# Residual dynamic filtering, gating, ternary convolution and spatial attention on image pairs

A Trainium2 kernel in raw Bass, and a series of changes to it. Each change is traced through the code, then its result is given.

Each of four groups puts two 64-channel images on 128 partitions and passes them through a per-pixel dynamic filter, a sigmoid gate, a thresholded convolution and spatial self-attention, each added into `xw`. Attention runs in seven blocks of 448 queries; a block takes 25 key steps in which the tensor engine makes scores, the scalar engine writes exponentials into the five slots of `Pb`, and the vector and pool engines sum them into `accD` and `accP`. While one block runs, the score maxima of the next are formed in PSUM tiles, reduced by the vector engine and appended to `Qa` as extra rows. Denominators, reciprocals and `finish` for a block run inside the block that follows it or, for a group's last block, after that block. Every engine has its own instruction stream, and counting semaphores, several with a nonzero starting count, order all the buffers.

## The inputs

The reference program's inputs, by name, type and shape:

~~~text
x: float32 [8, 64, 56, 56]
L0_conv_w1: float32 [12, 64]
L0_conv_b1: float32 [12]
L0_conv_w2: float32 [576, 12]
L0_conv_b2: float32 [576]
L0_conv_ws: float32 [9, 64]
L0_conv_bs: float32 [9]
L0_conv_fn_std: float32 [576]
L1_conv_Wq: float32 [8, 64]
L1_conv_bq: float32 [8]
L1_conv_Wk: float32 [8, 64]
L1_conv_bk: float32 [8]
L1_conv_Wv: float32 [64, 64]
L1_conv_bv: float32 [64]
L2_conv_weight: float32 [64, 64, 3, 3]
L2_conv_bias: float32 [64]
L3_conv_q_w: float32 [16, 64]
L3_conv_k_w: float32 [16, 64]
L3_conv_v_w: float32 [64, 64]
~~~

## The kernel

This version passes the check below. Parts that the changes do not touch are left out, as marked.

~~~python
from contextlib import ExitStack
import concourse.bass as bass
from concourse import mybir
F32 = mybir.dt.float32
F32R = mybir.dt.float32r
BF16 = mybir.dt.bfloat16
ALU = mybir.AluOpType
ACT = mybir.ActivationFunctionType
X = mybir.AxisListType.X
ds = bass.ds
B, C, H, W = 8, 64, 56, 56
P = 2 * C
GROUPS = B // 2
HW = H * W
ROWS = 8
CH = ROWS * W
NJ = HW // CH
PW = W + 2
PADDED = PW * (H + 2) + 4
TAPS = 9
MID = 12
CR = 8
DK = 16
GAIN_OVER_K = float(2.0 ** 0.5) / 3
THRESHOLD = 0.05
SP2 = 2 * PW
NSP = H // 2
PART = 2 * TAPS
PITCH = 32
QC = 128
NQ = -(-HW // QC)
KROWS = 6 * DK
BLK = CH // 4
FINISH_STEP = 3
NMAX = 2 * 4 * NJ
PSLOTS = 5
TAP_BANKS = 3
POOL_TAPS = 4
DVE_SUMS = (3, 7, 11, 15, 19, 23, 24)
TURN = 7
TO_ACCP = 5
LAST_MAX_STEP = 21
MAX_BANKS = [(4, 5)[i % 2] if i < 20 else (4, 5, 7)[i % 3] for i in range(NMAX)]
COLS = {}
_at = 0
for _name, _n in (("w1", 2 * MID), ("ws", PART), ("wv", P), ("wk", 2 * CR), ("qk3", 4 * DK), ("wv3", P),
                  ("w2", TAPS * P), ("wq", P), ("conv", TAPS * P)):
    COLS[_name] = (_at, _at + _n)
    _at += _n
WCOLS = _at
VEC = {"b2": (0, 9), "fn": (9, 18), "b1": (18, 19), "bk": (19, 20), "bq": (20, 21), "bv": (21, 22),
       "bc": (22, 23), "bs": (23, 32)}
VCOLS = 32
CST = {"ident": (0, P), "pair": (P, 2 * P), "half": (2 * P, 3 * P), "half8": (3 * P, 4 * P),
       "sel": (4 * P, (4 + TAPS) * P)}
CCOLS = (4 + TAPS) * P
def key_rows(j):
    return min(QC, HW - j * QC)
def pool_sums_upto(j):
    return sum(1 for i in range(max(j, 1) + 1) if i not in DVE_SUMS)
def dve_sums_upto(j):
    return sum(1 for i in range(j + 1) if i in DVE_SUMS)
POOL_SUMS = pool_sums_upto(NQ - 1)
NDVE = len(DVE_SUMS)
def max_bank_used(i):
    return max([k + 1 for k in range(i) if MAX_BANKS[k] == MAX_BANKS[i]], default=0)
def max_tiles_at(j):
    n = LAST_MAX_STEP + 1
    return range(NMAX * min(j, n) // n, NMAX * min(j + 1, n) // n)
def build(nc, x, w1t, b1, w2t, b2, wst, bs, fn, wq, bq, wkt, bk, wvt, bv, wc, bc, q3t, k3t, v3t, cst, out):
    with ExitStack() as ctx:
        def sb(name, shape, dt=F32):
            return ctx.enter_context(nc.sbuf_tensor(name, shape, dt))
        def sem(name):
            return ctx.enter_context(nc.semaphore(name))
# ... lines 76 to 110 left out
        U = sb("U", [P, P])
# ... lines 112 to 115 left out
        VT = sb("VT", [QC, NQ, P])
        Pb = sb("Pb", [QC, PSLOTS, 2, CH])
        flat = Pb[:, :, :, :].rearrange("p a b c -> p (a b c)")
        tneg = flat[:, 0:TAPS * P]
        prod = flat[:, 0:TAPS * CH].rearrange("p (t n) -> p t n", t=TAPS)
        flat = VT[:, :, :].rearrange("p a b -> p (a b)")
        pu = flat[:, 0:3 * CH].rearrange("p (a n) -> p a n", a=3)
        SF = Qa[0:3 * PITCH, 0, :]
        accP = sb("accP", [QC, 2, CH])
        accQ = sb("accQ", [QC, 2, CH])
        accD = sb("accD", [QC, 2, CH])
        att, gated = accP, accD
        nmt = sb("nmt", [BLK, NMAX])
        nm = sb("nm", [BLK, 2, 8])
        mp = sb("mp", [BLK, 8, 3], BF16)
        Osb = sb("Osb", [P, CH])
        Rr = sb("Rr", [P, CH])
        fin = sb("fin", [P, CH])
        PS = ctx.enter_context(nc.psum_tensor("PS", [P, 8, 512], F32))
        small = PS[:, 7, :]
        ACCB = 4
        OB = 6
        sTb = PS[:, 0:NJ, :].bitcast(BF16)
        rowb = PS[:, 7, :].bitcast(BF16)
        def pad_rows(t, r0, n, c0=0):
            return t[:, r0 * PW + c0:(r0 + n) * PW + c0].rearrange("p (r w) -> p r w", w=PW)[:, :, 0:W]
        def pad_rows_at(t, off, n):
            return t[:, ds(off, n * PW)].rearrange("p (r w) -> p r w", w=PW)[:, :, 0:W]
        def rows(ap):
            return ap.rearrange("p (r w) -> p r w", w=W)
        def wcol(name):
            return wz[:, COLS[name][0]:COLS[name][1]]
        def v(name, n=P):
            return vec[0:n, VEC[name][0]:VEC[name][1]]
# ... lines 150 to 225 left out
            def blk(name, a, n, p=cc):
                return wz[p, COLS[name][0] + a:COLS[name][0] + a + n]
# ... lines 228 to 240 left out
        LOADED = 16 * len(loads)
        LINKS = 31
        block = ctx.enter_context(nc.Block())
        @block.sync
        def _(sp):
            sp.dma_start(xin[:, :], x[0]).then_inc(x_loaded, 16)
            sp.sem_inc(stored, 16)
            sp.sem_inc(qk_loaded, 16)
            for first in (ocopy, d_ready, recip, fin_done):
                sp.sem_inc(first, 1)
            sp.wait_ge(zeroed, 1)
            for dst, src in loads:
                sp.dma_start(dst, src).then_inc(w_loaded, 16)
            def spread():
                for h in range(2):
                    for dst, base, order in ((Qa, 2 * DK * h, (0, 0, 1, 0, 2, 1)),
                                             (Ka, 2 * DK * h + DK, (0, 1, 0, 2, 0, 1))):
                        for r, part in enumerate(order):
                            sp.dma_start(dst[DK * r:DK * r + DK, h, :],
                                         parts[base:base + DK, part, :]).then_inc(qk_loaded, 16)
            def store(g):
                with sp.Fori(0, NJ) as s:
                    sp.wait_ge(fin_done, NJ * g + s + 2)
                    sp.dma_start(out[g][:, ds(s * CH, CH)], xw[:, ds(s * CH, CH)]).then_inc(stored, 16)
            def group(g, last):
                sp.wait_ge(part_l, NJ * g + NJ)
                spread()
                if not last:
                    sp.dma_start(xin[:, :], x[g + 1]).then_inc(x_loaded, 16)
                store(g)
            with sp.Fori(0, GROUPS - 1) as g:
                group(g, False)
            group(GROUPS - 1, True)
            sp.wait_ge(stored, 16 * (NJ * GROUPS + 1))
        def low_part(dve, g, j):
            c = slice(j * CH, (j + 1) * CH)
            dve.wait_ge(part_m, NJ * g + j + 1)
            nc.vector.tensor_tensor(parts[:, 2, c], rest[:, j % 2, :], parts[:, 1, c],
                                    ALU.subtract).then_inc(part_l, 1)
        @block.vector
        def _(dve):
            nc.vector.memset(wz[:, :], 0.0)
            nc.vector.memset(vec[:, :], 0.0).then_inc(zeroed, 1)
            nc.vector.memset(xnp[:, :], 0.0)
            nc.vector.memset(xh[:, :].bitcast(F32), 0.0)
            nc.vector.memset(xl[:, :].bitcast(F32), 0.0).then_inc(borders, 1)
            nc.vector.memset(ones[:, :], 1.0)
            nc.vector.memset(sfp[:, :, :, :], 0.0)
            nc.vector.memset(mhalf[:, :], -0.5)
            nc.vector.memset(VT[key_rows(NQ - 1):QC, NQ - 1, :], 0.0)
            nc.vector.memset(phalf[:, :], 0.5)
            nc.vector.memset(Ka[KROWS:KROWS + 3, :, :], 1.0)
            dve.sem_inc(prod_ready, TAP_BANKS)
            dve.sem_inc(mx_free, 1)
            dve.sem_inc(psum_dve, NDVE)
            dve.wait_ge(w_loaded, LOADED)
            nc.vector.tensor_copy(selb[:, :, :], cs[0:3 * PITCH, CST["sel"][0]:CST["sel"][1]]
                                  .rearrange("p (t c) -> p t c", t=TAPS))
            nc.vector.tensor_copy(identb[:, :], identf)
            nc.vector.tensor_scalar(tneg, wcol("conv"), -THRESHOLD, None, ALU.is_lt)
            nc.vector.tensor_scalar(wcol("conv"), wcol("conv"), THRESHOLD, None, ALU.is_gt).then_inc(consts, 1)
            dve.wait_ge(consts, 1)
            nc.vector.tensor_tensor(wt[:, :], wcol("conv"), tneg, ALU.subtract).then_inc(consts, 1)
            with dve.Fori(0, GROUPS) as g:
                n = [0]
                def link(ins):
                    n[0] += 1
                    ins.then_inc(dve_step, 1)
                    dve.wait_ge(dve_step, LINKS * g + n[0])
                def stats(layer, src):
# ... lines 311 to 317 left out
                    nc.vector.scalar_tensor_tensor(out=sq[:, :], in0=dm[:, :], scalar=dm[:, :], in1=mv[:, 1:2],
                                                   op0=ALU.mult, op1=ALU.add).then_inc(gn_sq[layer], 1)
                    dve.wait_ge(gn_pv[layer], g + 1)
                    nc.vector.tensor_scalar(ve[:, :], small[:, 1:2], 1e-5, None, ALU.add).then_inc(gn_ve[layer], 1)
                    dve.wait_ge(gn_rstd[layer], g + 1)
                    nc.vector.scalar_tensor_tensor(out=nb[:, :], in0=small[:, 0:1], scalar=-1.0, in1=rstd[:, :],
# ... lines 324 to 328 left out
                nc.vector.tensor_scalar(y1[:, :], small[0:2 * MID, 2:3], v("b1", 2 * MID), 0.0,
                                        ALU.add, ALU.max).then_inc(y1_ready, 1)
                dve.wait_ge(y_ready, g + 1)
                link(nc.vector.tensor_tensor(yf[:, :], small[:, 8:8 + TAPS], v("b2"), ALU.add))
# ... lines 333 to 339 left out
                link(nc.vector.tensor_scalar(ys[:, 5:6], ys[:, 4:5], 1e-10, None, ALU.add))
                link(nc.vector.reciprocal(ys[:, 0:1], ys[:, 5:6]))
                link(nc.vector.scalar_tensor_tensor(out=cf[:, :], in0=yf[:, :], scalar=ys[:, 0:1], in1=v("fn"),
                                                    op0=ALU.mult, op1=ALU.mult))
                def per_pixel(i):
                    return sfs[:, i, :].unsqueeze(2).to_broadcast([SP2, 2 * NSP, TAPS])
                dve.wait_ge(sfT_ready, g + 1)
                link(nc.vector.tensor_tensor(
                    sf[:, :, :], PS[0:SP2, OB, 0:2 * NSP * TAPS].rearrange("p (n t) -> p n t", t=TAPS),
                    v("bs", SP2).unsqueeze(1).to_broadcast([SP2, 2 * NSP, TAPS]), ALU.add))
                link(nc.vector.reduce_sum(sfs[:, 0, :], sf[:, :, :], X))
                link(nc.vector.tensor_scalar(sfs[:, 1, :], sfs[:, 0, :], 1.0 / TAPS, None, ALU.mult))
# ... lines 352 to 356 left out
                dve.wait_ge(sfsd_ready, g + 1)
                link(nc.vector.tensor_scalar(sfs[:, 0, :], sfs[:, 4, :], 1e-10, None, ALU.add))
                link(nc.vector.reciprocal(sfs[:, 2, :], sfs[:, 0, :]))
                link(nc.vector.scalar_tensor_tensor(out=sf[:, :, :], in0=sf[:, :, :], scalar=GAIN_OVER_K,
                                                    in1=per_pixel(2), op0=ALU.mult, op1=ALU.mult))
                sfv = sf[:, :, :].rearrange("p (n b) t -> p n (b t)", b=2)
                sf2v = sf2[:, :, :].rearrange("p (n b) t -> p n (b t)", b=2)
                link(nc.vector.tensor_copy(sfp[:, :, 0, 0:PART], sfv))
                link(nc.vector.tensor_tensor(sf2v, sfv, sfp[:, :, 0, 0:PART], ALU.subtract))
                link(nc.vector.tensor_copy(sfp[:, :, 1, 0:PART], sf2v))
                nc.vector.tensor_tensor(sfp[:, :, 2, 0:PART], sf2v, sfp[:, :, 1, 0:PART], ALU.subtract).then_inc(sfp_ready, 1)
                def tap(j, t):
                    k = NJ * g + j
                    dve.wait_ge(tap_ready, TAPS * k + t + 1)
                    if t < POOL_TAPS:
                        dve.wait_ge(pool_step, 2 * k + 1)
                    else:
                        dve.wait_ge(accum_ready, k + 1)
                    nc.vector.scalar_tensor_tensor(
                        out=rows(prod[:, t, :]), in0=rows(PS[:, t % TAP_BANKS, 0:CH]), scalar=cf[:, t:t + 1],
                        in1=pad_rows_at(xnp, j * (ROWS * PW) + (t // 3) * PW + t % 3, ROWS),
                        op0=ALU.mult, op1=ALU.mult).then_inc(prod_ready, 1)
                def l0_sum(j):
                    dve.wait_ge(accum_ready, NJ * g + j + 2)
                    dve.wait_ge(pooltaps, NJ * g + j + 2)
                    nc.vector.tensor_tensor(xw[:, ds(j * CH, CH)], PS[:, ACCB, 0:CH], pu[:, 2, :],
                                            ALU.add).then_inc(l0_done, 1)
                dve.wait_ge(stored, 16 * (NJ * g + 1))
                for t in range(TAPS):
                    tap(0, t)
                with dve.Fori(1, NJ) as j:
                    for t in range(TAPS):
                        if t == POOL_TAPS:
# ... lines 390 to 395 left out
                dve.wait_ge(km_ps, g + 1)
                link(nc.vector.tensor_tensor(km[:, 0:1], small[0:2 * CR, 20:21], v("bk", 2 * CR), ALU.add))
                nc.vector.tensor_tensor(km[:, 1:2], km[:, 0:1], v("bq", 2 * CR), ALU.mult).then_inc(km_ready, 1)
                dve.wait_ge(u_ps, g + 1)
                link(nc.vector.tensor_copy(uc[:, :], small[:, 21:23]))
                nc.vector.tensor_scalar(U[:, :], halfm, uc[:, 0:1], None, ALU.mult).then_inc(U_ready, 1)
                def l1_add(j):
                    dve.wait_ge(gated_ready, NJ * g + j + 1)
                    nc.vector.tensor_tensor(xw[:, j * CH:(j + 1) * CH], xw[:, j * CH:(j + 1) * CH],
                                            gated[:, j % 2, :], ALU.add).then_inc(l1_done, 1)
                for j in range(NJ):
                    dve.wait_ge(att_ready, NJ * g + j + 1)
# ... lines 408 to 422 left out
                with dve.Fori(0, NJ) as j:
                    dve.wait_ge(conv_ready, NJ * g + j + 1)
                    nc.vector.scalar_tensor_tensor(out=xw[:, ds(j * CH, CH)], in0=PS[:, j, 0:CH], scalar=v("bc"),
                                                   in1=xw[:, ds(j * CH, CH)], op0=ALU.add,
                                                   op1=ALU.add).then_inc(l2_done, 1)
                dve.wait_ge(l2_done, NJ * g + NJ)
                stats(3, xw)
                for j in range(NJ):
                    c = slice(j * CH, (j + 1) * CH)
                    dve.wait_ge(part_h, NJ * g + j + 1)
                    if j >= 2:
                        dve.wait_ge(part_l, NJ * g + j - 1)
                    nc.vector.tensor_tensor(rest[:, j % 2, :], PS[0:4 * DK, j, 0:CH], parts[:, 0, c],
                                            ALU.subtract).then_inc(rest_h, 1)
                    if j:
                        low_part(dve, g, j - 1)
                low_part(dve, g, NJ - 1)
                def max_tile(i, sidx):
                    dve.wait_ge(mx_ready, NMAX * sidx + i + 1)
                    nc.vector.reduce_max(nmt[:, i:i + 1], PS[0:BLK, MAX_BANKS[i], 0:CH], X,
                                         negate=True).then_inc(mx_free, 1)
                def split_max(sidx):
                    def step(ins, k):
                        ins.then_inc(mxstep, 1)
                        dve.wait_ge(mxstep, 4 * sidx + k)
                    dve.wait_ge(mx_free, NMAX * (sidx + 1) + 1)
                    step(nc.vector.tensor_reduce(nm[:, 0, :], nmt[:, :].rearrange("p (a b) -> p a b", b=NJ), X,
                                                 ALU.min), 1)
                    step(nc.vector.tensor_copy(mp[:, :, 0], nm[:, 0, :]), 2)
                    step(nc.vector.tensor_tensor(nm[:, 1, :], nm[:, 0, :], mp[:, :, 0], ALU.subtract), 3)
                    step(nc.vector.tensor_copy(mp[:, :, 1], nm[:, 1, :]), 4)
                    nc.vector.tensor_tensor(mp[:, :, 2], nm[:, 1, :], mp[:, :, 1], ALU.subtract).then_inc(negm, 1)
                def reciprocals(sidx, i):
                    if i == 0:
                        dve.wait_ge(d_ready, sidx + 2)
                        dve.wait_ge(fin_done, sidx + 1)
                    ins = nc.vector.reciprocal(Rr[:, i * BLK:(i + 1) * BLK], PS[:, 7, i * BLK:(i + 1) * BLK])
                    if i == 3:
                        ins.then_inc(recip, 1)
                def superblock(sidx, first, last):
                    for j in range(NQ):
                        if not last:
                            for i in max_tiles_at(j):
                                max_tile(i, sidx + 1)
                            if j == LAST_MAX_STEP:
                                split_max(sidx + 1)
                        if FINISH_STEP <= j < FINISH_STEP + 4 and not first:
                            reciprocals(sidx - 1, j - FINISH_STEP)
                        if j in DVE_SUMS:
                            r = key_rows(j)
                            dve.wait_ge(exp_done, NQ * sidx + j + 1)
                            e = Pb[0:r, j % PSLOTS, :, :]
                            if j == DVE_SUMS[0]:
                                dve.wait_ge(d_ready, sidx + 1)
                                nc.vector.tensor_copy(accD[0:r, :, :], e).then_inc(psum_dve, 1)
                            else:
                                dve.wait_ge(psum_dve, NDVE * (sidx + 1) + dve_sums_upto(j) - 1)
                                nc.vector.tensor_tensor(accD[0:r, :, :], accD[0:r, :, :], e,
                                                        ALU.add).then_inc(psum_dve, 1)
                for i in range(NMAX):
                    max_tile(i, NJ * g)
                split_max(NJ * g)
                superblock(NJ * g, True, False)
                with dve.Fori(1, NJ - 1) as s:
                    superblock(NJ * g + s, False, False)
                superblock(NJ * g + NJ - 1, False, True)
                for i in range(4):
                    reciprocals(NJ * g + NJ - 1, i)
                assert n[0] == LINKS, n[0]
        @block.scalar
        def _(act):
            act.sem_inc(pv_done, PSLOTS)
            act.wait_ge(borders, 1)
            with act.Fori(0, GROUPS) as g:
                def normalise(layer, dst, src, done):
                    for j in range(NJ):
                        nc.scalar.activation(dst(j), rows(src[:, j * CH:(j + 1) * CH]), ACT.Identity,
                                             bias=nb[:, :], scale=rstd[:, :]).then_inc(done, 1)
                def padded(t):
                    return lambda j: pad_rows(t, ROWS * j + 1, ROWS, 1)
# ... lines 503 to 511 left out
                for j in range(NJ):
                    act.wait_ge(l1_ps, NJ * g + j + 1)
                    if j >= 2:
                        act.wait_ge(gated_ready, NJ * g + j - 1)
                    nc.scalar.activation(att[:, j % 2, :], PS[:, 3 + j % 3, 0:CH], ACT.Sigmoid,
                                         bias=uc[:, 1:2]).then_inc(att_ready, 1)
                act.wait_ge(gn_nb[2], g + 1)
# ... lines 519 to 526 left out
                def middle_part(j):
                    act.wait_ge(rest_h, NJ * g + j + 1)
                    nc.scalar.activation(parts[:, 1, j * CH:(j + 1) * CH], rest[:, j % 2, :],
                                         ACT.Copy).then_inc(part_m, 1)
                for j in range(NJ):
                    act.wait_ge(qk_ps, NJ * g + j + 1)
                    if j == 0:
                        act.wait_ge(qk_loaded, 16 * (24 * g + 1))
                    nc.scalar.activation(parts[:, 0, j * CH:(j + 1) * CH], PS[0:4 * DK, j, 0:CH],
                                         ACT.Copy).then_inc(part_h, 1)
                    if j:
                        middle_part(j - 1)
                middle_part(NJ - 1)
                for i in range(NJ):
                    m = min(4, NQ - 4 * i)
                    r = key_rows(NQ - 1) if m < 4 else QC
                    act.wait_ge(v_ps, NJ * g + i + 1)
                    nc.scalar.activation(VT[0:r, 4 * i:4 * i + m, :],
                                         PS[0:r, i, 0:m * P].rearrange("p (a b) -> p a b", b=P),
                                         ACT.Copy).then_inc(v_ready, 1)
                def max_rows(sidx, s):
                    act.wait_ge(mrow_ps, sidx + 1)
                    nc.scalar.activation(Qa[KROWS:KROWS + 3, :, ds(s * CH, CH)],
                                         rowb[KROWS:KROWS + 3, 0:2 * CH].rearrange("p (h n) -> p h n", h=2),
                                         ACT.Copy).then_inc(mrow, 1)
                def exps(sidx, steps):
                    for j in steps:
                        r = key_rows(j)
                        act.wait_ge(st_ready, NQ * sidx + j + 1)
                        act.wait_ge(pv_done, NQ * sidx + j + 1)
                        i = (j - PSLOTS) % NQ
                        if i in DVE_SUMS:
                            act.wait_ge(psum_dve, NDVE * (sidx + (j >= PSLOTS)) + dve_sums_upto(i))
                        else:
                            act.wait_ge(psum_pool, POOL_SUMS * (sidx + (j >= PSLOTS)) + pool_sums_upto(i))
                        nc.scalar.activation(Pb[0:r, j % PSLOTS, :, :], PS[0:r, 2 * (j % 2):2 * (j % 2) + 2, 0:CH],
                                             ACT.Exp).then_inc(exp_done, 1)
                def copy_output(sidx):
                    act.wait_ge(pv_done, NQ * (sidx + 1) + PSLOTS)
                    act.wait_ge(fin_done, sidx + 1)
                    nc.scalar.activation(Osb[:, :], PS[:, OB, 0:CH], ACT.Copy).then_inc(ocopy, 1)
                max_rows(NJ * g, 0)
                exps(NJ * g, range(0, TURN))
                with act.Fori(0, NJ - 1) as s:
                    exps(NJ * g + s, range(TURN, NQ))
                    max_rows(NJ * g + s + 1, s + 1)
                    copy_output(NJ * g + s)
                    exps(NJ * g + s + 1, range(0, TURN))
                exps(NJ * g + NJ - 1, range(TURN, NQ))
                copy_output(NJ * g + NJ - 1)
        @block.gpsimd
        def _(pool):
            pool.sem_inc(psum_pool, POOL_SUMS)
            pool.sem_inc(pooltaps, 1)
            pool.sem_inc(pool_step, 2)
            pool.wait_ge(borders, 1)
            pool.wait_ge(consts, 1)
            STEPS = 2 * NJ
            with pool.Fori(0, GROUPS) as g:
                def power(layer):
                    pool.wait_ge(gn_ve[layer], g + 1)
                    nc.gpsimd.tensor_tensor(rstd[:, :], ve[:, :], mhalf[:, 0:1], ALU.pow).then_inc(gn_rstd[layer], 1)
                power(0)
                pool.wait_ge(yvar_ready, g + 1)
                nc.gpsimd.tensor_tensor(ys[:, 4:5], ys[:, 3:4], phalf[:, 0:1], ALU.pow).then_inc(ysd_ready, 1)
                pool.wait_ge(sfvar_ready, g + 1)
                nc.gpsimd.tensor_tensor(sfs[:, 4, :], sfs[:, 3, :], phalf[0:SP2, 0:2 * NSP],
                                        ALU.pow).then_inc(sfsd_ready, 1)
                with pool.Fori(0, NJ) as j:
                    k = NJ * g + j
                    pool.wait_ge(pooltaps, k + 1)
                    pool.wait_ge(prod_ready, TAPS * k + 2 + TAP_BANKS)
                    nc.gpsimd.tensor_tensor(pu[:, 0, :], prod[:, 0, :], prod[:, 1, :], ALU.add)
                    pool.wait_ge(prod_ready, TAPS * k + 4 + TAP_BANKS)
                    nc.gpsimd.tensor_tensor(pu[:, 1, :], prod[:, 2, :], prod[:, 3, :], ALU.add).then_inc(pool_step, 1)
                    pool.wait_ge(pool_step, 2 * k + 3)
                    nc.gpsimd.tensor_tensor(pu[:, 0, :], pu[:, 0, :], pu[:, 1, :], ALU.add).then_inc(pool_step, 1)
                    pool.wait_ge(pool_step, 2 * k + 4)
                    pool.wait_ge(l0_done, k + 1)
                    nc.gpsimd.tensor_tensor(pu[:, 2, :], pu[:, 0, :], xin[:, ds(j * CH, CH)],
                                            ALU.add).then_inc(pooltaps, 1)
                power(1)
                power(2)
                power(3)
                def finish(sidx, s):
                    pool.wait_ge(ocopy, sidx + 2)
                    pool.wait_ge(recip, sidx + 2)
                    nc.gpsimd.tensor_tensor(fin[:, :], Osb[:, :], Rr[:, :], ALU.mult).then_inc(fin_step, 1)
                    pool.wait_ge(fin_step, sidx + 1)
                    nc.gpsimd.tensor_tensor(xw[:, ds(s * CH, CH)], xw[:, ds(s * CH, CH)], fin[:, :],
                                            ALU.add).then_inc(fin_done, 1)
                def superblock(sidx, s, first):
                    for j in range(1, NQ):
                        if j not in DVE_SUMS:
                            pool.wait_ge(exp_done, NQ * sidx + j + 1)
                            if j == 1:
                                nc.gpsimd.tensor_tensor(accQ[:, :, :], Pb[:, 0, :, :], Pb[:, 1, :, :],
                                                        ALU.add).then_inc(psum_pool, 2)
                                continue
                            if j == TO_ACCP:
                                pool.wait_ge(d_ready, sidx + 1)
                            pool.wait_ge(psum_pool, POOL_SUMS * (sidx + 1) + pool_sums_upto(j) - 1)
                            nc.gpsimd.tensor_tensor((accQ if j < TO_ACCP else accP)[:, :, :],
                                                    (accQ if j <= TO_ACCP else accP)[:, :, :],
                                                    Pb[:, j % PSLOTS, :, :], ALU.add).then_inc(psum_pool, 1)
                        if j == FINISH_STEP + 5 and not first:
                            finish(sidx - 1, s - 1)
                superblock(NJ * g, 0, True)
                with pool.Fori(1, NJ) as s:
                    superblock(NJ * g + s, s, False)
                finish(NJ * g + NJ - 1, NJ - 1)
        @block.tensor
        def _(pe):
            mm = nc.tensor.matmul
            pe.sem_inc(accum_ready, 1)
            pe.sem_inc(l0_done, 1)
            pe.wait_ge(consts, 2)
            pe.wait_ge(w_loaded, LOADED)
            with pe.Fori(0, GROUPS) as g:
                def pair_stats(layer):
                    pe.wait_ge(gn_mean[layer], g + 1)
                    mm(small[:, 0:1], pair, mv[:, 0:1], start=True, stop=True).then_inc(gn_pm[layer], 1)
                    pe.wait_ge(gn_sq[layer], g + 1)
                    mm(small[:, 1:2], pair, sq[:, :], start=True, stop=True).then_inc(gn_pv[layer], 1)
                pair_stats(0)
                pe.wait_ge(pooled_ready, 2 * g + 1)
                mm(small[0:2 * MID, 2:3], wcol("w1"), pooled[:, 0:1], start=True, stop=True).then_inc(mid_ready, 1)
                pe.wait_ge(y1_ready, g + 1)
                for t in range(TAPS):
                    last = mm(small[:, 8 + t:9 + t], wcol("w2")[0:2 * MID, t * P:(t + 1) * P], y1[:, :],
                              start=True, stop=True)
                last.then_inc(y_ready, 1)
                pe.wait_ge(xn_ready[0], NJ * (g + 1))
                pe.wait_ge(ocopy, NJ * g + 1)
                for i in range(NSP):
                    last = mm(PS[0:SP2, OB, i * PART:(i + 1) * PART], xnp[:, (2 * i + 1) * PW + 1:(2 * i + 3) * PW + 1], wcol("ws"),
                              start=True, stop=True)
                last.then_inc(sfT_ready, 1)
                pe.wait_ge(sfp_ready, g + 1)
# ... lines 666 to 671 left out
                def spread_tap(j, t):
                    k = NJ * g + j
                    pe.wait_ge(prod_ready, TAPS * k + t + 1)
                    mm(PS[:, t % TAP_BANKS, 0:CH], selb[:, t, :], SF[:, ds(j * CH, CH)],
                       start=True, stop=True).then_inc(tap_ready, 1)
                def add_tap(j, t):
                    k = NJ * g + j
                    pe.wait_ge(prod_ready, TAPS * k + t + 1 + TAP_BANKS)
                    if t == POOL_TAPS:
                        pe.wait_ge(l0_done, k + 1)
                    ins = mm(PS[:, ACCB, 0:CH], identf, prod[:, t, :], start=(t == POOL_TAPS), stop=(t == TAPS - 1))
                    if t == TAPS - 1:
                        ins.then_inc(accum_ready, 1)
                def taps(j, first):
                    for t in range(TAPS):
                        spread_tap(j, t)
                        if t in (1, 2) and not first:
                            add_tap(j - 1, TAPS - 3 + t)
                        if t - 2 >= POOL_TAPS:
                            add_tap(j, t - 2)
# ... lines 692 to 698 left out
                pe.wait_ge(pooled_ready, 2 * g + 2)
                mm(small[0:2 * CR, 20:21], wcol("wk"), pooled[:, 1:2], start=True, stop=True).then_inc(km_ps, 1)
                pe.wait_ge(km_ready, g + 1)
                mm(small[:, 21:22], wcol("wq")[0:2 * CR], km[:, 0:1], start=True, stop=True)
                mm(small[:, 22:23], half8[0:2 * CR], km[:, 1:2], start=True, stop=True).then_inc(u_ps, 1)
                for j in range(NJ):
                    pe.wait_ge(xn_ready[1], NJ * g + j + 1)
# ... lines 706 to 710 left out
                    mm(PS[:, j % 3, 0:CH], wcol("wv"), xnj, start=True, stop=True)
                    mm(PS[:, 3 + j % 3, 0:CH], U[:, :], xnj, start=True, stop=True).then_inc(l1_ps, 1)
                pair_stats(2)
                with pe.Fori(0, NJ) as j:
# ... lines 715 to 722 left out
                for j in range(NJ):
                    pe.wait_ge(xn_ready[3], NJ * g + j + 1)
                    mm(PS[0:4 * DK, j, 0:CH], wcol("qk3"), xnf[:, j * CH:(j + 1) * CH],
                       start=True, stop=True).then_inc(qk_ps, 1)
                for j in range(NQ):
                    r = key_rows(j)
# ... lines 729 to 734 left out
                def max_tile(i, sidx, s, recips):
                    h, blk, t = i // (4 * NJ), i // NJ % 4, i % NJ
                    pe.wait_ge(mx_free, NMAX * sidx + max_bank_used(i) + 1)
                    if MAX_BANKS[i] == 7 and 7 not in MAX_BANKS[:i]:
                        pe.wait_ge(recip, recips)
                    mm(PS[0:BLK, MAX_BANKS[i], 0:CH], Qa[0:KROWS, h, ds(s * CH + blk * BLK, BLK)],
                       Ka[0:KROWS, h, t * CH:(t + 1) * CH], start=True, stop=True).then_inc(mx_ready, 1)
                def max_rows(sidx):
                    pe.wait_ge(negm, sidx + 1)
                    for i in range(8):
                        last = nc.tensor.transpose(rowb[KROWS:KROWS + 3, i * BLK:(i + 1) * BLK], mp[:, i, :],
                                                   identb[0:BLK, 0:BLK])
                    last.then_inc(mrow_ps, 1)
                def scores(j, s, h):
                    r = key_rows(j)
                    ins = mm(PS[0:r, 2 * (j % 2) + h, 0:CH], Ka[0:KROWS + 3, h, j * QC:j * QC + r],
                             Qa[0:KROWS + 3, h, ds(s * CH, CH)], start=True, stop=True)
                    if h == 1:
                        ins.then_inc(st_ready, 1)
                def denominators(sidx):
                    pe.wait_ge(psum_pool, POOL_SUMS * (sidx + 2))
                    pe.wait_ge(psum_dve, NDVE * (sidx + 2))
                    for h in range(2):
                        mm(PS[C * h:C * h + C, 7, 0:CH], ones[:, :], accP[:, h, :], start=True, stop=False)
                        last = mm(PS[C * h:C * h + C, 7, 0:CH], ones[:, :], accD[:, h, :], start=False, stop=True)
                    last.then_inc(d_ready, 1)
                def superblock(sidx, s, first, last_one):
                    for j in range(NQ):
                        tiles = [] if last_one else list(max_tiles_at(j))
                        def next_tile():
                            if tiles:
                                max_tile(tiles.pop(0), sidx + 1, s + 1, sidx + 1)
                        if j == 0:
                            next_tile()
                            next_tile()
                        pe.wait_ge(exp_done, NQ * sidx + j + 1)
                        if j == 0:
                            pe.wait_ge(ocopy, sidx + 1)
                        for h in range(2):
                            last = mm(PS[C * h:C * h + C, OB, 0:CH], VT[:, j, C * h:C * h + C],
                                      Pb[:, j % PSLOTS, h, :], start=(j == 0), stop=(j == NQ - 1))
                        last.then_inc(pv_done, 1)
                        for h in range(2):
                            if j < NQ - 2:
                                scores(j + 2, s, h)
                            next_tile()
                        while tiles:
                            next_tile()
                        if j == FINISH_STEP - 1 and not first:
                            denominators(sidx - 1)
                        if j == LAST_MAX_STEP + 2 and not last_one:
                            max_rows(sidx + 1)
                    if not last_one:
                        pe.wait_ge(mrow, sidx + 2)
                        for j in range(2):
                            for h in range(2):
                                scores(j, s + 1, h)
# ... lines 792 to 818 left out
def kernel(**inputs):
# ... lines 820 to 839 left out
    args = [nc.dram_tensor(k, w.shape, mybir.dt.from_np(w.dtype), kind="ExternalInput").ap()
            for k, w in arrays.items()]
    out = nc.dram_tensor("out", (GROUPS, P, HW), F32, kind="ExternalOutput").ap()
# ... lines 843 to 846 left out
~~~

## The check

Each version is built for the chip and then run in the instruction-level simulator with its race detector on. The run must end, and the outputs must be finite and agree with the reference within bounds. A version can fail by a data race (a PSUM bank conflict among them), a semaphore race, a deadlock, NaN or inf, wrong values, a read of memory that it has not written, or a refusal by the build. The simulator fills memory that was never written with NaN and refuses most reads of bytes that still belong to an earlier tile.

## Change 1, to the kernel above

~~~diff
--- before.py
+++ after.py
@@ -260,7 +260,7 @@
                                          parts[base:base + DK, part, :]).then_inc(qk_loaded, 16)
             def store(g):
                 with sp.Fori(0, NJ) as s:
-                    sp.wait_ge(fin_done, NJ * g + s + 2)
+                    sp.wait_ge(fin_done, NJ * g + s + 1)
                     sp.dma_start(out[g][:, ds(s * CH, CH)], xw[:, ds(s * CH, CH)]).then_inc(stored, 16)
             def group(g, last):
                 sp.wait_ge(part_l, NJ * g + NJ)
@@ -271,7 +271,7 @@
             with sp.Fori(0, GROUPS - 1) as g:
                 group(g, False)
             group(GROUPS - 1, True)
-            sp.wait_ge(stored, 16 * (NJ * GROUPS + 1))
+            sp.wait_ge(stored, 16 * NJ * GROUPS)
         def low_part(dve, g, j):
             c = slice(j * CH, (j + 1) * CH)
             dve.wait_ge(part_m, NJ * g + j + 1)
@@ -291,7 +291,7 @@
             nc.vector.memset(phalf[:, :], 0.5)
             nc.vector.memset(Ka[KROWS:KROWS + 3, :, :], 1.0)
             dve.sem_inc(prod_ready, TAP_BANKS)
-            dve.sem_inc(mx_free, 1)
+            dve.sem_inc(mx_free, 2)
             dve.sem_inc(psum_dve, NDVE)
             dve.wait_ge(w_loaded, LOADED)
             nc.vector.tensor_copy(selb[:, :, :], cs[0:3 * PITCH, CST["sel"][0]:CST["sel"][1]]
@@ -369,7 +369,7 @@
                     k = NJ * g + j
                     dve.wait_ge(tap_ready, TAPS * k + t + 1)
                     if t < POOL_TAPS:
-                        dve.wait_ge(pool_step, 2 * k + 1)
+                        dve.wait_ge(pooltaps, k + 1)
                     else:
                         dve.wait_ge(accum_ready, k + 1)
                     nc.vector.scalar_tensor_tensor(
~~~

The change lowers the `fin_done` wait in `store` and the closing `stored` wait, raises the starting count of `mx_free` to two, and makes early taps wait on `pooltaps` instead of `pool_step`. Two things are to be checked: whether each `max_tile` matmul still waits until its bank's previous maximum has been read, and whether `store` reads each `xw` chunk only after `finish` has written it.

`max_tile` on the tensor engine waits `pe.wait_ge(mx_free, NMAX * sidx + max_bank_used(i) + 1)`, and each vector `reduce_max` adds 1. In block 0, tiles 0 and 2 share bank 4, so `max_bank_used(2)` is 1 and tile 2 asks for 2. From a start of 1, that count means tile 0 has been reduced. `dve.sem_inc(mx_free, 2)` supplies 2 before any reduction, so tile 2's matmul writes bank 4 with nothing ordering it against the vector engine's read of tile 0. The Trainium skill's PSUM page says the hardware does not arbitrate two engines on one bank and quadrant, so a chip is harmed too.

`fin_done` starts at 1, and `finish` for block 0 makes it 2. The store of chunk 0 now asks for 1, so its DMA reads `xw` unordered against `finish`: a second fault. That `finish` writes at step 8 of block 1, long after block 0's maxima are reduced, so bank 4 is met first.

Verdict: it fails with a data race.

Result: the version failed with a data race.

~~~text
PsumBankConflict: PSUM bank conflict (core 0): DVE READ(PS) and the earlier PE WRITE(PS) both use PSUM bank 4, partitions 0-31, and nothing orders them: the earlier instruction is PE instruction #350 and engine DVE is only synchronized with PE instructions through #348. Two engines may not access one 2048-byte PSUM bank within the same 32-partition quadrant at the same time, reads included and whether or not their bytes overlap (here partitions 0-111 on PE and 0-111 on DVE): the bank is one single-ported RAM per partition and the hardware does not arbitrate. On trn2 the NEFF runs to completion and NRT reports TRAINIUM_NC_ERROR_TYPE_PSUM_COLLISION (NRT_EXEC_COMPLETED_WITH_ERR, code 1004), a colliding read can return corrupted data and a colliding Activation or DVE write is mostly dropped; measured for every pairing of a PE write, an Activation read or write and a DVE read or write in one block, clean across quadrants and across banks. Order the two with a semaphore wait, or put them on different banks. (neuron-cc's scheduler fences such pairs, in a pass concourse does not run; Tile serializes the accesses to each PSUM bank.)
[cut]
~~~

## Change 2, to the kernel above

~~~diff
--- before.py
+++ after.py
@@ -37,10 +37,8 @@
 TAP_BANKS = 3
 POOL_TAPS = 4
 DVE_SUMS = (3, 7, 11, 15, 19, 23, 24)
-TURN = 7
-TO_ACCP = 5
 LAST_MAX_STEP = 21
-MAX_BANKS = [(4, 5)[i % 2] if i < 20 else (4, 5, 7)[i % 3] for i in range(NMAX)]
+MAX_BANKS = [(4, 5)[i % 2] if i < 14 else (4, 5, 7)[i % 3] for i in range(NMAX)]
 COLS = {}
 _at = 0
 for _name, _n in (("w1", 2 * MID), ("ws", PART), ("wv", P), ("wk", 2 * CR), ("qk3", 4 * DK), ("wv3", P),
@@ -122,7 +120,6 @@
         pu = flat[:, 0:3 * CH].rearrange("p (a n) -> p a n", a=3)
         SF = Qa[0:3 * PITCH, 0, :]
         accP = sb("accP", [QC, 2, CH])
-        accQ = sb("accQ", [QC, 2, CH])
         accD = sb("accD", [QC, 2, CH])
         att, gated = accP, accD
         nmt = sb("nmt", [BLK, NMAX])
@@ -452,13 +449,10 @@
                     step(nc.vector.tensor_tensor(nm[:, 1, :], nm[:, 0, :], mp[:, :, 0], ALU.subtract), 3)
                     step(nc.vector.tensor_copy(mp[:, :, 1], nm[:, 1, :]), 4)
                     nc.vector.tensor_tensor(mp[:, :, 2], nm[:, 1, :], mp[:, :, 1], ALU.subtract).then_inc(negm, 1)
-                def reciprocals(sidx, i):
-                    if i == 0:
-                        dve.wait_ge(d_ready, sidx + 2)
-                        dve.wait_ge(fin_done, sidx + 1)
-                    ins = nc.vector.reciprocal(Rr[:, i * BLK:(i + 1) * BLK], PS[:, 7, i * BLK:(i + 1) * BLK])
-                    if i == 3:
-                        ins.then_inc(recip, 1)
+                def reciprocals(sidx):
+                    dve.wait_ge(d_ready, sidx + 2)
+                    dve.wait_ge(fin_done, sidx + 1)
+                    nc.vector.reciprocal(Rr[:, :], PS[:, 7, 0:CH]).then_inc(recip, 1)
                 def superblock(sidx, first, last):
                     for j in range(NQ):
                         if not last:
@@ -466,8 +460,8 @@
                                 max_tile(i, sidx + 1)
                             if j == LAST_MAX_STEP:
                                 split_max(sidx + 1)
-                        if FINISH_STEP <= j < FINISH_STEP + 4 and not first:
-                            reciprocals(sidx - 1, j - FINISH_STEP)
+                        if j == FINISH_STEP and not first:
+                            reciprocals(sidx - 1)
                         if j in DVE_SUMS:
                             r = key_rows(j)
                             dve.wait_ge(exp_done, NQ * sidx + j + 1)
@@ -486,8 +480,7 @@
                 with dve.Fori(1, NJ - 1) as s:
                     superblock(NJ * g + s, False, False)
                 superblock(NJ * g + NJ - 1, False, True)
-                for i in range(4):
-                    reciprocals(NJ * g + NJ - 1, i)
+                reciprocals(NJ * g + NJ - 1)
                 assert n[0] == LINKS, n[0]
         @block.scalar
         def _(act):
@@ -549,8 +542,8 @@
                     nc.scalar.activation(Qa[KROWS:KROWS + 3, :, ds(s * CH, CH)],
                                          rowb[KROWS:KROWS + 3, 0:2 * CH].rearrange("p (h n) -> p h n", h=2),
                                          ACT.Copy).then_inc(mrow, 1)
-                def exps(sidx, steps):
-                    for j in steps:
+                def superblock(sidx, s, more):
+                    for j in range(NQ):
                         r = key_rows(j)
                         act.wait_ge(st_ready, NQ * sidx + j + 1)
                         act.wait_ge(pv_done, NQ * sidx + j + 1)
@@ -566,14 +559,9 @@
                     act.wait_ge(fin_done, sidx + 1)
                     nc.scalar.activation(Osb[:, :], PS[:, OB, 0:CH], ACT.Copy).then_inc(ocopy, 1)
                 max_rows(NJ * g, 0)
-                exps(NJ * g, range(0, TURN))
                 with act.Fori(0, NJ - 1) as s:
-                    exps(NJ * g + s, range(TURN, NQ))
-                    max_rows(NJ * g + s + 1, s + 1)
-                    copy_output(NJ * g + s)
-                    exps(NJ * g + s + 1, range(0, TURN))
-                exps(NJ * g + NJ - 1, range(TURN, NQ))
-                copy_output(NJ * g + NJ - 1)
+                    superblock(NJ * g + s, s, True)
+                superblock(NJ * g + NJ - 1, NJ - 1, False)
         @block.gpsimd
         def _(pool):
             pool.sem_inc(psum_pool, POOL_SUMS)
@@ -620,16 +608,14 @@
                         if j not in DVE_SUMS:
                             pool.wait_ge(exp_done, NQ * sidx + j + 1)
                             if j == 1:
-                                nc.gpsimd.tensor_tensor(accQ[:, :, :], Pb[:, 0, :, :], Pb[:, 1, :, :],
+                                pool.wait_ge(d_ready, sidx + 1)
+                                nc.gpsimd.tensor_tensor(accP[:, :, :], Pb[:, 0, :, :], Pb[:, 1, :, :],
                                                         ALU.add).then_inc(psum_pool, 2)
-                                continue
-                            if j == TO_ACCP:
-                                pool.wait_ge(d_ready, sidx + 1)
-                            pool.wait_ge(psum_pool, POOL_SUMS * (sidx + 1) + pool_sums_upto(j) - 1)
-                            nc.gpsimd.tensor_tensor((accQ if j < TO_ACCP else accP)[:, :, :],
-                                                    (accQ if j <= TO_ACCP else accP)[:, :, :],
-                                                    Pb[:, j % PSLOTS, :, :], ALU.add).then_inc(psum_pool, 1)
-                        if j == FINISH_STEP + 5 and not first:
+                            else:
+                                pool.wait_ge(psum_pool, POOL_SUMS * (sidx + 1) + pool_sums_upto(j) - 1)
+                                nc.gpsimd.tensor_tensor(accP[:, :, :], accP[:, :, :], Pb[:, j % PSLOTS, :, :],
+                                                        ALU.add).then_inc(psum_pool, 1)
+                        if j == FINISH_STEP + 2 and not first:
                             finish(sidx - 1, s - 1)
                 superblock(NJ * g, 0, True)
                 with pool.Fori(1, NJ) as s:
~~~

The change drops `accQ`, takes reciprocals in one instruction, moves `finish` earlier, brings bank 7 into `MAX_BANKS` sooner, and replaces `exps` on the scalar engine with `superblock`. Two things are to be checked: whether the scalar engine still raises `mrow` and `ocopy` once per block as their waiters require, and whether bank 7's denominators are read before a max tile overwrites them.

`mrow` rises in the scalar engine's `max_rows`, `ocopy` in the copy into `Osb`. The diff deletes the loop's `max_rows(NJ * g + s + 1, s + 1)` and both `copy_output` calls, and the new `superblock` holds only 25 exponentials. In group 0, `max_rows(NJ * g, 0)` brings `mrow` to 1. After step 24 of block 0 the tensor engine runs `pe.wait_ge(mrow, sidx + 2)`, which needs 2, ahead of `scores(j, s + 1, h)`. The scalar engine enters block 1 at `act.wait_ge(st_ready, NQ * sidx + j + 1)`, which needs 26, and the 26th increment comes from those very scores. Each engine waits for the other. `ocopy` also stays at 1 while step 0 of block 1 needs 2, but that wait lies beyond the stop.

Bank 7 is first used by tile 14, in step 5. It waits for `recip` at `sidx + 1`, which the single reciprocal of step 3 raises after `denominators` of step 2. That place holds.

Verdict: it deadlocks.

Result: the version deadlocked.

~~~text
DeadlockException: Deadlock detected!
simulate(): machine quiescent with 14 timeline(s) still parked — deadlock:
  Core 0: PE waits for ACT, ACT waits for PE.
  The program has branches, so an instruction said to be still to come may never run.
  Core 0: PE is stuck at I-3701 (Matmult, kernel.py:736): max_rows_ready (Sem181) is 1 and must be >= 2. ACT I-1830 (Activation, kernel.py:542) adds 1 on each pass of its loop, and ACT is stuck in that loop at I-1843.
  Core 0: ACT is stuck at I-1843 (EventSemaphore, just before kernel.py:555): scores_ready (Sem182) is 25 and must be >= 26. PE I-3291 (Matmult, kernel.py:736) adds 1 on each pass of its loop, and PE is stuck in that loop at I-3701; 74 more instructions would add to it.
[cut]
~~~

## Change 3, to the kernel above

~~~diff
--- before.py
+++ after.py
@@ -620,16 +620,14 @@
                         if j not in DVE_SUMS:
                             pool.wait_ge(exp_done, NQ * sidx + j + 1)
                             if j == 1:
-                                nc.gpsimd.tensor_tensor(accQ[:, :, :], Pb[:, 0, :, :], Pb[:, 1, :, :],
+                                pool.wait_ge(d_ready, sidx + 1)
+                                nc.gpsimd.tensor_tensor(accP[:, :, :], Pb[:, 0, :, :], Pb[:, 1, :, :],
                                                         ALU.add).then_inc(psum_pool, 2)
-                                continue
-                            if j == TO_ACCP:
-                                pool.wait_ge(d_ready, sidx + 1)
-                            pool.wait_ge(psum_pool, POOL_SUMS * (sidx + 1) + pool_sums_upto(j) - 1)
-                            nc.gpsimd.tensor_tensor((accQ if j < TO_ACCP else accP)[:, :, :],
-                                                    (accQ if j <= TO_ACCP else accP)[:, :, :],
-                                                    Pb[:, j % PSLOTS, :, :], ALU.add).then_inc(psum_pool, 1)
-                        if j == FINISH_STEP + 5 and not first:
+                            else:
+                                pool.wait_ge(psum_pool, POOL_SUMS * (sidx + 1) + pool_sums_upto(j) - 1)
+                                nc.gpsimd.tensor_tensor(accP[:, :, :], accP[:, :, :], Pb[:, j % PSLOTS, :, :],
+                                                        ALU.add).then_inc(psum_pool, 1)
+                        if j == FINISH_STEP + 2 and not first:
                             finish(sidx - 1, s - 1)
                 superblock(NJ * g, 0, True)
                 with pool.Fori(1, NJ) as s:
~~~

The change accumulates all of the pool engine's partial sums in `accP` instead of starting in `accQ`, and calls `finish` at step 5 rather than step 8. Two things are to be checked: whether the `d_ready` wait keeps the first `accP` write behind the previous block's `denominators`, and whether `finish` can wait on `recip` at step 5 without a circular wait.

`denominators(sidx - 1)` reads `accP` in step 2 of block `sidx`, and its last matmul raises `d_ready`, which starts at 1, to `sidx + 1`. The pool engine's first `accP` write, at `j == 1`, waits for exactly that count. Matmuls complete in program order, so both halves of `accP` have been read. The wait can be met: step 2 needs exponentials 0 to 2, whose `psum_pool` waits concern sums 20 to 22 of the preceding block. Exponential 5 is the first to need the sum at `j == 1`.

`finish(sidx - 1)` now follows sum 5 and needs `ocopy` and `recip` at `sidx + 1`. The scalar engine issues `copy_output` of that block before exponential 0 of this one. `recip` rises with the fourth reciprocal, in vector step 6. The maxima read up to there, tiles 0 to 16, are issued by tensor step 6, behind exponential 6. That exponential needs `psum_pool` at `18 * (sidx + 1) + 2`, the sum at `j == 1`, which precedes `finish` on the pool queue. No circle closes.

Verdict: it passes the check.

Result: the version passed the check.

## Change 4, on top of change 3

~~~diff
--- before.py
+++ after.py
@@ -37,10 +37,8 @@
 TAP_BANKS = 3
 POOL_TAPS = 4
 DVE_SUMS = (3, 7, 11, 15, 19, 23, 24)
-TURN = 7
-TO_ACCP = 5
 LAST_MAX_STEP = 21
-MAX_BANKS = [(4, 5)[i % 2] if i < 20 else (4, 5, 7)[i % 3] for i in range(NMAX)]
+MAX_BANKS = [(4, 5)[i % 2] if i < 14 else (4, 5, 7)[i % 3] for i in range(NMAX)]
 COLS = {}
 _at = 0
 for _name, _n in (("w1", 2 * MID), ("ws", PART), ("wv", P), ("wk", 2 * CR), ("qk3", 4 * DK), ("wv3", P),
@@ -122,7 +120,6 @@
         pu = flat[:, 0:3 * CH].rearrange("p (a n) -> p a n", a=3)
         SF = Qa[0:3 * PITCH, 0, :]
         accP = sb("accP", [QC, 2, CH])
-        accQ = sb("accQ", [QC, 2, CH])
         accD = sb("accD", [QC, 2, CH])
         att, gated = accP, accD
         nmt = sb("nmt", [BLK, NMAX])
@@ -452,13 +449,10 @@
                     step(nc.vector.tensor_tensor(nm[:, 1, :], nm[:, 0, :], mp[:, :, 0], ALU.subtract), 3)
                     step(nc.vector.tensor_copy(mp[:, :, 1], nm[:, 1, :]), 4)
                     nc.vector.tensor_tensor(mp[:, :, 2], nm[:, 1, :], mp[:, :, 1], ALU.subtract).then_inc(negm, 1)
-                def reciprocals(sidx, i):
-                    if i == 0:
-                        dve.wait_ge(d_ready, sidx + 2)
-                        dve.wait_ge(fin_done, sidx + 1)
-                    ins = nc.vector.reciprocal(Rr[:, i * BLK:(i + 1) * BLK], PS[:, 7, i * BLK:(i + 1) * BLK])
-                    if i == 3:
-                        ins.then_inc(recip, 1)
+                def reciprocals(sidx):
+                    dve.wait_ge(d_ready, sidx + 2)
+                    dve.wait_ge(fin_done, sidx + 1)
+                    nc.vector.reciprocal(Rr[:, :], PS[:, 7, 0:CH]).then_inc(recip, 1)
                 def superblock(sidx, first, last):
                     for j in range(NQ):
                         if not last:
@@ -466,8 +460,8 @@
                                 max_tile(i, sidx + 1)
                             if j == LAST_MAX_STEP:
                                 split_max(sidx + 1)
-                        if FINISH_STEP <= j < FINISH_STEP + 4 and not first:
-                            reciprocals(sidx - 1, j - FINISH_STEP)
+                        if j == FINISH_STEP and not first:
+                            reciprocals(sidx - 1)
                         if j in DVE_SUMS:
                             r = key_rows(j)
                             dve.wait_ge(exp_done, NQ * sidx + j + 1)
@@ -486,8 +480,7 @@
                 with dve.Fori(1, NJ - 1) as s:
                     superblock(NJ * g + s, False, False)
                 superblock(NJ * g + NJ - 1, False, True)
-                for i in range(4):
-                    reciprocals(NJ * g + NJ - 1, i)
+                reciprocals(NJ * g + NJ - 1)
                 assert n[0] == LINKS, n[0]
         @block.scalar
         def _(act):
@@ -549,8 +542,8 @@
                     nc.scalar.activation(Qa[KROWS:KROWS + 3, :, ds(s * CH, CH)],
                                          rowb[KROWS:KROWS + 3, 0:2 * CH].rearrange("p (h n) -> p h n", h=2),
                                          ACT.Copy).then_inc(mrow, 1)
-                def exps(sidx, steps):
-                    for j in steps:
+                def superblock(sidx, s, more):
+                    for j in range(NQ):
                         r = key_rows(j)
                         act.wait_ge(st_ready, NQ * sidx + j + 1)
                         act.wait_ge(pv_done, NQ * sidx + j + 1)
@@ -561,19 +554,15 @@
                             act.wait_ge(psum_pool, POOL_SUMS * (sidx + (j >= PSLOTS)) + pool_sums_upto(i))
                         nc.scalar.activation(Pb[0:r, j % PSLOTS, :, :], PS[0:r, 2 * (j % 2):2 * (j % 2) + 2, 0:CH],
                                              ACT.Exp).then_inc(exp_done, 1)
-                def copy_output(sidx):
+                    if more:
+                        max_rows(sidx + 1, s + 1)
                     act.wait_ge(pv_done, NQ * (sidx + 1) + PSLOTS)
                     act.wait_ge(fin_done, sidx + 1)
                     nc.scalar.activation(Osb[:, :], PS[:, OB, 0:CH], ACT.Copy).then_inc(ocopy, 1)
                 max_rows(NJ * g, 0)
-                exps(NJ * g, range(0, TURN))
                 with act.Fori(0, NJ - 1) as s:
-                    exps(NJ * g + s, range(TURN, NQ))
-                    max_rows(NJ * g + s + 1, s + 1)
-                    copy_output(NJ * g + s)
-                    exps(NJ * g + s + 1, range(0, TURN))
-                exps(NJ * g + NJ - 1, range(TURN, NQ))
-                copy_output(NJ * g + NJ - 1)
+                    superblock(NJ * g + s, s, True)
+                superblock(NJ * g + NJ - 1, NJ - 1, False)
         @block.gpsimd
         def _(pool):
             pool.sem_inc(psum_pool, POOL_SUMS)
~~~

The change removes `accQ`, merges four reciprocals into one, lets max tiles use bank 7 from tile 14, and folds the scalar engine's `exps` and `copy_output` into `superblock`. Two things are to be checked: whether the `recip` wait keeps bank 7's denominators intact until they are read, and whether the scalar order of exponentials, `max_rows` and output copy satisfies every waiter without deadlock.

`denominators` fills bank 7 in step 2, and the vector engine reads `PS[:, 7, 0:CH]` in one reciprocal in step 3. Since 14 % 3 is 2, tile 14 is the first in bank 7, and `max_tiles_at(5)` covers tiles 12 to 14. Before its matmul stands `pe.wait_ge(recip, recips)` with `sidx + 1`; `recip` starts at 1 and reaches that count with `reciprocals(sidx - 1)`. The vector engine gets there on tiles 0 to 9 and `d_ready`, all issued by tensor steps 0 to 3, so the denominators are read first and step 5 is not blocked for good.

The scalar engine runs 25 exponentials, `max_rows(sidx + 1, s + 1)`, then the copy. Exponential 24 needs scores issued in step 22; `mrow_ps` comes from step 23, which needs exponential 23. That `max_rows` brings `mrow` to `sidx + 2`, the tensor engine's closing wait. The copy needs the PV of step 24, issued ahead of that wait, and `fin_done` at `sidx + 1`, given by `finish(sidx - 1)` in pool step 5 or, for a group's first block, ahead of that block. It raises `ocopy` to `sidx + 2`, as the next block's step 0 requires.

Verdict: it passes the check.

Result: the version passed the check.

## Change 5, on top of change 3

~~~diff
--- before.py
+++ after.py
@@ -599,40 +599,36 @@
                     nc.gpsimd.tensor_tensor(pu[:, 0, :], prod[:, 0, :], prod[:, 1, :], ALU.add)
                     pool.wait_ge(prod_ready, TAPS * k + 4 + TAP_BANKS)
                     nc.gpsimd.tensor_tensor(pu[:, 1, :], prod[:, 2, :], prod[:, 3, :], ALU.add).then_inc(pool_step, 1)
-                    pool.wait_ge(pool_step, 2 * k + 3)
+                    pool.wait_ge(pool_step, 2 * k + 1)
                     nc.gpsimd.tensor_tensor(pu[:, 0, :], pu[:, 0, :], pu[:, 1, :], ALU.add).then_inc(pool_step, 1)
-                    pool.wait_ge(pool_step, 2 * k + 4)
+                    pool.wait_ge(pool_step, 2 * k + 2)
                     pool.wait_ge(l0_done, k + 1)
                     nc.gpsimd.tensor_tensor(pu[:, 2, :], pu[:, 0, :], xin[:, ds(j * CH, CH)],
                                             ALU.add).then_inc(pooltaps, 1)
                 power(1)
                 power(2)
                 power(3)
-                def finish(sidx, s):
-                    pool.wait_ge(ocopy, sidx + 2)
-                    pool.wait_ge(recip, sidx + 2)
+                def superblock(sidx, s):
+                    for j in range(1, NQ):
+                        if j in DVE_SUMS:
+                            continue
+                        pool.wait_ge(exp_done, NQ * sidx + j + 1)
+                        if j == 1:
+                            pool.wait_ge(d_ready, sidx)
+                            nc.gpsimd.tensor_tensor(accP[:, :, :], Pb[:, 0, :, :], Pb[:, 1, :, :],
+                                                    ALU.add).then_inc(psum_pool, 2)
+                        else:
+                            pool.wait_ge(psum_pool, POOL_SUMS * (sidx + 1) + pool_sums_upto(j) - 1)
+                            nc.gpsimd.tensor_tensor(accP[:, :, :], accP[:, :, :], Pb[:, j % PSLOTS, :, :],
+                                                    ALU.add).then_inc(psum_pool, 1)
+                    pool.wait_ge(ocopy, sidx + 1)
+                    pool.wait_ge(recip, sidx + 1)
                     nc.gpsimd.tensor_tensor(fin[:, :], Osb[:, :], Rr[:, :], ALU.mult).then_inc(fin_step, 1)
                     pool.wait_ge(fin_step, sidx + 1)
                     nc.gpsimd.tensor_tensor(xw[:, ds(s * CH, CH)], xw[:, ds(s * CH, CH)], fin[:, :],
                                             ALU.add).then_inc(fin_done, 1)
-                def superblock(sidx, s, first):
-                    for j in range(1, NQ):
-                        if j not in DVE_SUMS:
-                            pool.wait_ge(exp_done, NQ * sidx + j + 1)
-                            if j == 1:
-                                pool.wait_ge(d_ready, sidx + 1)
-                                nc.gpsimd.tensor_tensor(accP[:, :, :], Pb[:, 0, :, :], Pb[:, 1, :, :],
-                                                        ALU.add).then_inc(psum_pool, 2)
-                            else:
-                                pool.wait_ge(psum_pool, POOL_SUMS * (sidx + 1) + pool_sums_upto(j) - 1)
-                                nc.gpsimd.tensor_tensor(accP[:, :, :], accP[:, :, :], Pb[:, j % PSLOTS, :, :],
-                                                        ALU.add).then_inc(psum_pool, 1)
-                        if j == FINISH_STEP + 2 and not first:
-                            finish(sidx - 1, s - 1)
-                superblock(NJ * g, 0, True)
-                with pool.Fori(1, NJ) as s:
-                    superblock(NJ * g + s, s, False)
-                finish(NJ * g + NJ - 1, NJ - 1)
+                with pool.Fori(0, NJ) as s:
+                    superblock(NJ * g + s, s)
         @block.tensor
         def _(pe):
             mm = nc.tensor.matmul
~~~

The change lowers the `pool_step` and `d_ready` waits on the pool engine and moves the `finish` work to the end of its own `superblock`, with lower `ocopy` and `recip` counts. Two things are to be checked: whether each `pu` sum waits for the sums it reads, given the starting count of `pool_step`, and whether `Osb` and `Rr` hold the same block's data when `fin` is computed.

`pool_step` starts at 2, and each trip adds 1 after the sum into `pu[:, 1, :]` and 1 after the third sum: 3 and 4 in trip 0. The third sum reads `pu[:, 0, :]`, a view of `VT` written by the first sum, which carries no increment; count 3 is what covers it. `pool.wait_ge(pool_step, 2 * k + 1)` asks for 1, true from the start, so that read is unordered after the write. `2 * k + 2` leaves the fourth sum equally open. The Trainium skill's GPSIMD page measures stale reads between partitions of different cores; here each core rereads its own, so this place breaks the check's ordering rule.

`ocopy` and `recip` also start at 1, and `copy_output(sidx)` and `reciprocals` for block `sidx` bring them to `sidx + 2`. Waiting for `sidx + 1`, block 0 computes `fin` with neither its `Osb` nor its `Rr` write awaited, a second fault that harms a chip. It lies in the superblocks, after the seven tap trips, so the `pu` race is met first.

Verdict: it fails with a data race.

Result: the version failed with a data race.

~~~text
RaceCondition: Single-core race (core 0)
READ(VT) without proper synchronization with prior op WRITE(VT) which is Pool instruction #9, but this READ is only synchronized with Pool instructions through #8.
Prior Instruction I-2334 :  PL TensorTensor wait:S[prod_ready]>=R[Pool_tmp_2331] out=[dt.float32@VT_set:[[3200, 128], [1, 448]]] in=[dt.float32@Pb_set:[[4480, 128], [1, 448]], dt.float32@Pb_set+448:[[4480, 128], [1, 448]]] op=AluOpType.add 
Current Instruction I-2344 :  PL TensorTensor wait:S[pool_step]>=R[Pool_tmp_2341] out=[dt.float32@VT_set:[[3200, 128], [1, 448]]] in=[dt.float32@VT_set:[[3200, 128], [1, 448]], dt.float32@VT_set+448:[[3200, 128], [1, 448]]] op=AluOpType.add  update:S[pool_step]++1
~~~

## Change 6, on top of change 4

~~~diff
--- before.py
+++ after.py
@@ -37,8 +37,10 @@
 TAP_BANKS = 3
 POOL_TAPS = 4
 DVE_SUMS = (3, 7, 11, 15, 19, 23, 24)
+TURN = 7
+TO_ACCP = 5
 LAST_MAX_STEP = 21
-MAX_BANKS = [(4, 5)[i % 2] if i < 14 else (4, 5, 7)[i % 3] for i in range(NMAX)]
+MAX_BANKS = [(4, 5)[i % 2] if i < 20 else (4, 5, 7)[i % 3] for i in range(NMAX)]
 COLS = {}
 _at = 0
 for _name, _n in (("w1", 2 * MID), ("ws", PART), ("wv", P), ("wk", 2 * CR), ("qk3", 4 * DK), ("wv3", P),
~~~

The change defines `TURN` and `TO_ACCP` again and has `MAX_BANKS` bring in bank 7 from tile 20 instead of tile 14. Two things are to be checked: whether `max_bank_used` and the `mx_free` waits still guard every bank's reuse under the new list, and whether the first bank 7 tile still comes after the `recip` that frees that bank.

Both engines take a tile's bank from `MAX_BANKS`, and `max_bank_used` is computed from the same list. Tiles 0 to 19 alternate banks 4 and 5, so tile `i` waits for tile `i - 2`. Tiles 20, 21 and 22 fall in banks 7, 4 and 5; tile 21 waits for tile 18 and tile 22 for tile 19. Tile 23 waits for tile 20, and from there the distance is three. `mx_free` starts at 1, so after tile `k` is reduced it is `NMAX * sidx + k + 2`, exactly what the next user of that bank asks for. Tile 0 asks for `NMAX * sidx + 1`, every tile of the earlier blocks.

Tile 20 is the one bank 7 tile for which `7 not in MAX_BANKS[:i]` holds, and `max_tiles_at(8)` covers tiles 20 and 21. It waits for `recip` at `sidx + 1`, from a start of 1, so `reciprocals(sidx - 1)` has read the denominators. The vector engine issues that reciprocal in step 3, after tiles 0 to 9 and the `d_ready` of tensor step 2. Nothing it needs comes from step 8.

Verdict: it passes the check.

Result: the version passed the check.
